# A change to a kernel

A Trainium2 kernel in Tile. Each change is traced through the code before it is run; then its result is given, and at the end why.

## The inputs

From the reference program:

~~~python
kernel_name = 'mk_gps_d4_gnn_r16_1f8160'
~~~

The reference program's inputs, by name, type and shape:

~~~text
x: float32 [3125, 256]
src: int32 [50000]
dst: int32 [50000]
edge_weight: float32 [50000]
L0_gnn_W: float32 [256, 256]
L0_gnn_att_src: float32 [4, 64]
L0_gnn_att_dst: float32 [4, 64]
L0_gnn_bias: float32 [256]
L0_gnn_gamma: float32 [256]
L0_gnn_beta: float32 [256]
L0_mix_w_qkv: float32 [256, 768]
L0_mix_b_qkv: float32 [768]
L0_mix_kln_g: float32 [32]
L0_mix_kln_b: float32 [32]
L0_mix_vln_g: float32 [32]
L0_mix_vln_b: float32 [32]
L0_mix_w1: float32 [256, 256]
L0_mix_b1: float32 [256]
L0_mix_w2: float32 [256, 256]
L0_mix_b2: float32 [256]
L0_ffn_gate_w: float32 [256, 8]
L0_ffn_gate_b: float32 [8]
L0_ffn_W1: float32 [8, 256, 512]
L0_ffn_b1: float32 [8, 512]
L0_ffn_W2: float32 [8, 512, 256]
L0_ffn_b2: float32 [8, 256]
L1_gnn_c1_w1: float32 [256, 256]
L1_gnn_c1_b1: float32 [256]
L1_gnn_c1_w2: float32 [256, 256]
L1_gnn_c1_b2: float32 [256]
L1_gnn_c1_g: float32 [256]
L1_gnn_c1_b: float32 [256]
L1_gnn_bn1_g: float32 [256]
L1_gnn_bn1_b: float32 [256]
L1_gnn_c2_w1: float32 [256, 256]
L1_gnn_c2_b1: float32 [256]
L1_gnn_c2_w2: float32 [256, 256]
L1_gnn_c2_b2: float32 [256]
L1_gnn_c2_g: float32 [256]
L1_gnn_c2_b: float32 [256]
L1_gnn_bn2_g: float32 [256]
L1_gnn_bn2_b: float32 [256]
L1_mix_W_qkv: float32 [256, 384]
L1_mix_W_out: float32 [128, 256]
L1_mix_b_out: float32 [256]
L1_ffn_Wg: float32 [256, 8]
L1_ffn_bg: float32 [8]
L1_ffn_bias: float32 [8]
L1_ffn_W1: float32 [8, 256, 512]
L1_ffn_b1: float32 [8, 512]
L1_ffn_W2: float32 [8, 512, 256]
L1_ffn_b2: float32 [8, 256]
L2_gnn_W: float32 [256, 256]
L2_gnn_att_src: float32 [8, 32]
L2_gnn_att_dst: float32 [8, 32]
L2_gnn_bias: float32 [256]
L2_gnn_gamma: float32 [256]
L2_gnn_beta: float32 [256]
L2_mix_W_qkv: float32 [256, 768]
L2_mix_b_qkv: float32 [768]
L2_mix_W_out: float32 [256, 256]
L2_mix_b_out: float32 [256]
L2_ffn_attention_mask: float32 [8, 1, 1, 256]
L2_ffn_wr: float32 [256, 1]
L2_ffn_br: float32 [1]
L2_ffn_w1: float32 [256, 1024]
L2_ffn_b1: float32 [1024]
L2_ffn_w2: float32 [1024, 256]
L2_ffn_b2: float32 [256]
L3_gnn_W1: float32 [256, 512]
L3_gnn_b1: float32 [512]
L3_gnn_W2: float32 [512, 512]
L3_gnn_b2: float32 [512]
L3_gnn_W3: float32 [512, 256]
L3_gnn_b3: float32 [256]
L3_mix_wq: float32 [256, 256]
L3_mix_wk: float32 [256, 256]
L3_mix_wv: float32 [256, 256]
L3_mix_wo: float32 [256, 256]
L3_mix_bo: float32 [256]
L3_mix_ln_k_g: float32 [64]
L3_mix_ln_k_b: float32 [64]
L3_mix_ln_v_g: float32 [64]
L3_mix_ln_v_b: float32 [64]
L3_ffn_Wr: float32 [256, 8]
L3_ffn_br: float32 [8]
L3_ffn_ln_g: float32 [8, 256]
L3_ffn_ln_b: float32 [8, 256]
L3_ffn_W1: float32 [8, 256, 1024]
L3_ffn_b1: float32 [8, 1024]
L3_ffn_W2: float32 [8, 1024, 256]
L3_ffn_b2: float32 [8, 256]
~~~

## The kernel

This version passes the check below. Parts that the changes do not touch are left out, as marked.

~~~python
import math
from contextlib import ExitStack
import concourse.bass as bass
import concourse.tile as tile
from concourse import bass_isa, mybir
from concourse._compat import with_exitstack
from concourse.masks import make_identity
F32 = mybir.dt.float32
BF16 = mybir.dt.bfloat16
I32 = mybir.dt.int32
F32R = mybir.dt.float32r
AF = mybir.ActivationFunctionType
ALU = mybir.AluOpType
AX = mybir.AxisListType
ET = mybir.EngineType
PSUM = bass.MemoryType.PSUM
DRAM = bass.MemoryType.DRAM
P = 128
N = 3125
D = 256
NB = 25
NP = NB * P
LAST = N - (NB - 1) * P
BB = 5
E = 50000
EP, EC = 125, 400
NC = 391
NS = 416
G = 4
# ... lines 30 to 35 stand in the diff
QS = NS // 4
RS = 16
J = 16
NR = 40
HALF = 15
FIRST = 14
PAIRS = [(t, 2) for t in range(0, 24, 2)] + [(24, 1)]
RB = 4
FULL = 255.5
SUPER = [(s, min(512, NP - s)) for s in range(0, NP, 512)]
IN_RANGE = "a block is how many of 24 comparisons hold: 0..24"
EXPERT_RANGE = "an expert is how many of 7 comparisons hold: 0..7"
def bc(ap, shape):
    idx, full = [], []
    own = list(ap.shape)
    for n in shape:
        if n is None:
            idx.append(slice(None))
            full.append(own.pop(0))
        else:
            idx.append(None)
            full.append(n)
    assert not own
    return ap[tuple(idx)].to_broadcast(full)
class Net:
    def __init__(self, ctx, tc, a, out):
        self.tc, self.nc, self.a, self.out = tc, tc.nc, a, out
        nc = tc.nc
        self.c = c = ctx.enter_context(self.pool("const", 1))
        self.dram = ctx.enter_context(tc.tile_pool(name="dram", bufs=1, space=DRAM))
        self.ident = c.tile([P, P], F32, name="ident")
        make_identity(nc, self.ident)
        self.cols = c.tile([P, P], F32, name="cols")
        nc.gpsimd.iota(self.cols, pattern=[[1, P]], base=0, channel_multiplier=0,
                       allow_small_or_imprecise_dtypes=True)
        self.row = c.tile([P, 1], F32, name="row")
        nc.gpsimd.iota(self.row, pattern=[[0, 1]], base=0, channel_multiplier=1,
                       allow_small_or_imprecise_dtypes=True)
        self.before = c.tile([P, P], F32, name="before")
        nc.vector.tensor_scalar(self.before, self.cols, self.row, None, op0=ALU.is_lt)
        self.earlier = c.tile([P, P], F32, name="earlier")
        nc.vector.tensor_scalar(self.earlier, self.cols, self.row, None, op0=ALU.is_gt)
        self.real = c.tile([P, 1], F32, name="real")
        nc.vector.tensor_scalar(self.real, self.row, float(LAST), None, op0=ALU.is_lt)
        self.low = c.tile([P, NE, NE], F32, name="low")
        nc.gpsimd.iota(self.low, pattern=[[1, NE], [-1, NE]], base=0, channel_multiplier=0,
                       allow_small_or_imprecise_dtypes=True)
        nc.vector.tensor_scalar(self.low, self.low, 0.0, None, op0=ALU.is_gt)
# ... lines 84 to 89 stand in the diff
        nc.vector.memset(self.ones3, 1.0)
        self.eps = c.tile([P, 1], F32, name="eps")
        nc.vector.memset(self.eps, EPS)
        self.back = self.dram.tile([2 * NP + ES * P, D], F32, name="back")
        self.turns = c.tile([P, NB, 2], F32, name="turns")
        nc.gpsimd.iota(self.turns, pattern=[[1, NB], [NB, 2]], base=1, channel_multiplier=0,
                       allow_small_or_imprecise_dtypes=True)
        self.x = c.tile([P, NB, D], F32, name="x")
    def load_x(self):
        for b in range(0, NB, BB):
            self.nc.sync.dma_start(self.x[:, b:b + BB, :],
                                   self.a["x"][b * P:(b + BB) * P].rearrange("(t p) f -> p t f", p=P))
    def pool(self, name, bufs, space=None, side=None):
        more = {} if space is None else dict(space=space)
        return self.tc.tile_pool(name=name, bufs=bufs, side=side, reuse_waits="tile", **more)
    def weight(self, pool, name):
        w = self.a[name]
        t = pool.tile([P, w.shape[0] // P, w.shape[1]], F32, name=name)
        self.nc.sync.dma_start(t, w.rearrange("(k p) f -> p k f", p=P))
        return t
    def plain(self, pool, name):
        w = self.a[name]
        t = pool.tile(list(w.shape), F32, name=name)
        self.nc.sync.dma_start(t, w)
        return t
    def rows(self, pool, name):
        w = self.a[name]
        n = w.shape[-1]
        t = pool.tile([P, n], F32, name=name + "_rows")
        self.nc.sync.dma_start(t, bass.AP(tensor=w.tensor, offset=w.offset, ap=[[0, P], [1, n]]))
        return t
    def edges(self):
        nc, tc, c = self.nc, self.tc, self.ec
        self.src = c.tile([P, NS], I32, name="src")
        self.dl = c.tile([P, NS], F32, name="dl")
        self.ew = c.tile([P, NS], F32, name="ew")
        self.blk = c.tile([1, NS], I32, name="blk")
# ... lines 127 to 134 left out
        with self.pool("edge", 1, side="right") as p:
# ... lines 136 to 138 left out
            flat = self.a["dst"].rearrange("p c -> (p c)")
            nc.scalar.dma_start(nxt[:EP - 1], flat[1:1 + (EP - 1) * EC].rearrange("(p c) -> p c", c=EC))
# ... lines 141 to 170 left out
            with tc.If(unsorted > 0):
                half = self.dram.tile([E, 4], F32, name="half")
                self.sort_by(rec, P, "low", half)
                with self.pool("again", 1) as ap:
# ... lines 175 to 177 left out
    def slots(self, then):
        nc, tc, listed = self.nc, self.tc, self.listed
        with self.pool("slot", 1, side="right") as p, self.pool("slot_ps", 1, PSUM) as ps:
# ... lines 181 to 195 left out
            nc.vector.tensor_tensor(k, fli[:, 1, :], fli[:, 0, :], ALU.subtract)
# ... lines 197 to 203 left out
            first, block = sb[:, 0, :NC], sb[:, 1, :NC]
# ... lines 205 to 208 left out
            nc.vector.tensor_copy(firsts, first)
# ... lines 210 to 222 left out
            nc.vector.tensor_tensor(b, t, sfb[:, 0, :], ALU.subtract)
            nc.vector.tensor_tensor(b, b, sfb[:, 1, :], ALU.add)
            nc.vector.tensor_scalar(b, b, float(NB - 1), None, op0=ALU.min)
            low = p.tile([n, 4], F32, name="low")
            nc.vector.tensor_scalar(low, t, sb[:, 0, NC:NC + 1], FAR, op0=ALU.is_ge, op1=ALU.mult)
            nc.vector.scalar_tensor_tensor(low, b, float(P), low, op0=ALU.mult, op1=ALU.add)
# ... lines 229 to 234 left out
            for i in range(4):
                nc.vector.tensor_scalar(rows[:, 1, i, :], gv[:, i, :, 1], low[:, i:i + 1], float(P),
                                        op0=ALU.subtract, op1=ALU.min)
# ... lines 238 to 253 left out
    def runs(self, ps, dl, b):
        nc, tc, n = self.nc, self.tc, QS
        with self.pool("run", 1, side="right") as p:
            marks = p.tile([n, 4, 5, P], F32, name="marks")
            reset, pen, later, earlier, firsts = (marks[:, :, i] for i in range(5))
            before = p.tile([n, 4, P], F32, name="before")
            nc.vector.tensor_scalar(before, dl, 0.0, None, op0=ALU.is_lt)
            after = p.tile([n, 4, P], F32, name="after")
# ... lines 262 to 280 left out
            nc.vector.tensor_tensor(firsts, later, reset, ALU.subtract)
# ... lines 282 to 296 left out
            first, last = fl[0:1, 0, :], fl[0:1, 1, :]
            whole, joined = (p.tile([1, NS + 1], F32, name=x) for x in ("whole", "joined"))
            nc.vector.memset(joined, 1.0)
            nc.vector.tensor_tensor(joined[:, 1:NS], first[:, 1:], last[:, :NS - 1], ALU.not_equal)
            nc.vector.tensor_tensor(whole[:, :NS], first, last, ALU.not_equal)
# ... lines 302 to 325 left out
    def sort_by(self, rec, nk, what, to):
        nc, tc = self.nc, self.tc
        with self.pool("so", 1) as p, self.pool("so2", 2) as p2, \
# ... lines 329 to 331 left out
            if what == "low":
# ... lines 333 to 342 left out
            after = p.tile([P, P], F32, name="after")
# ... lines 344 to 351 left out
            first = p.tile([P, nk], F32, name="first")
            nc.vector.tensor_tensor_scan(first, all_, zero[:, :nk], 0.0, ALU.add, ALU.add)
            nc.vector.tensor_sub(first, first, all_)
            nc.vector.tensor_tensor(first[:EP], first[:EP], q[:EP, 1, :], ALU.add)
            nc.vector.tensor_scalar(first, first, -1.0, None, op0=ALU.add)
            at = p.tile([EP, EC], F32, name="at")
            nc.vector.memset(at, 0.0)
            for b in range(nk):
# ... lines 360 to 362 left out
                nc.vector.tensor_tensor_scan(place, oh, zero[:EP], first[:EP, b:b + 1], ALU.add, ALU.add)
# ... lines 364 to 391 left out
    def normed(self, out, x, mv, rs, i):
        self.nc.vector.tensor_scalar(out, x, mv[:, i, 0:1], rs[:, i:i + 1], op0=ALU.subtract, op1=ALU.mult)
# ... lines 394 to 406 left out
    def three(self, row, out, left, parts, name):
        nc = self.nc
        for k in range(3):
            v = left if k else row
            nc.vector.tensor_copy(parts[:, k, :], v)
            if k < 2:
                nc.vector.tensor_tensor(left, v, parts[:, k, :], ALU.subtract)
# ... lines 414 to 429 left out
    def feat(self, q, xT, s, n, w, f0, more=()):
        nc = self.nc
        mm = [(w[:, k, f0:f0 + P], xT[:, k, s:s + n]) for k in range(w.shape[1])] + list(more)
        for i, (l, r) in enumerate(mm):
            nc.tensor.matmul(q, l, r, start=(i == 0), stop=(i == len(mm) - 1))
    def norm_group(self, p, ps, b, keep_xn=False, each=None, turn=True):
# ... lines 436 to 450 left out
    def norm_x(self, ps=None, **how):
        with self.pool("ln", 2) as p, ExitStack() as own:
            if ps is None:
                ps = own.enter_context(self.pool("ln_ps", 3, PSUM))
            for b in range(0, NB, BB):
                self.norm_group(p, ps, b, **how)
# ... lines 457 to 459 left out
    def blocks_of(self, t, n, engine):
        _, values = self.nc.values_load_multi_w_load_instructions(
# ... lines 462 to 468 left out
    def one_hot(self, pool, g, cols=None, **more):
        oh = pool.tile([P, G, P], F32, name="oh", **more)
# ... lines 471 to 475 left out
    def kept(self, pool, kept, g, n, dtype, name, **more):
        oh = pool.tile([P, n, P], dtype, name=name, **more)
# ... lines 478 to 484 left out
    def gather_sum(self, pool, ps, table, w, agg, weighted=False, ahead=7, steps=None, again=False):
        nc = self.nc
        sums = {}
        n = 1024 // w
        for g in range(NS // G):
# ... lines 490 to 495 left out
            if again:
# ... lines 497 to 506 left out
            if g:
                self.add_group(agg, g - 1, sums.pop(g - 1))
            sums[g] = self.sum_group(ps, oh, msg, w)
# ... lines 510 to 512 left out
        self.add_group(agg, g, sums.pop(g))
# ... lines 514 to 537 left out
    def gat_head(self, pool, ln, ps, pre, H, weights, al, room=None, ahead=None, **how):
# ... lines 539 to 542 left out
        for b in range(0, NB, BB):
            if ahead is not None:
                ahead(b)
            self.norm_group(ln, ps, b, **how)
# ... lines 547 to 558 left out
    def gat(self, pool, pre, H, tiny, side, ring, deg=None, after=None, head=None):
# ... lines 560 to 562 left out
        agg = pool.tile([P, NB, W], F32, name="agg")
# ... lines 564 to 573 left out
        with self.pool("once", 1) as op:
            left = op.tile([P, NB, 2, H], F32, name="left")
            nc.vector.tensor_copy(left, al.rearrange("p s t h -> p t s h"))
            for i in range(3):
                nc.vector.tensor_copy(dm3[..., i], left)
                if i < 2:
                    nc.vector.tensor_tensor(left, left, dm3[..., i], ALU.subtract)
        dmf = dm3.rearrange("p t s h k -> p (t s h k)")
        n = J // 2
        M = J * H
# ... lines 584 to 586 left out
        with ExitStack() as own:
# ... lines 588 to 598 left out
            flat = chain.rearrange("o i x -> o (i x)")
            borders = flat[:, 1:1 + 2 * X].rearrange("o (i h c) -> o i c h", i=2, c=C2)[:, :, :J]
# ... lines 601 to 630 left out
            def chain_of(b):
# ... lines 632 to 656 left out
                over = rp.tile([1, 2, J, H], F32, name="over")
                nc.vector.tensor_tensor(over, reached, joined.rearrange("o i h j -> o i j h"), ALU.add)
                nc.scalar.copy(carry, final)
                q = mm()
                for i in range(2):
                    nc.tensor.matmul(q[:M, i:i + 1], over[:, i].rearrange("o j h -> o (j h)"), self.ones[0:1, 0:1],
# ... lines 663 to 686 left out
                nc.vector.tensor_tensor(z, zs[:, 0], zs[:, 1], ALU.subtract)
# ... lines 688 to 710 left out
            def sums(g):
# ... lines 712 to 733 left out
            for b in range(2):
# ... lines 735 to 737 left out
                if b == 0:
                    for _ in chain_of(b):
                        pass
            for g in range(ng):
# ... lines 742 to 745 left out
                sums(g)
# ... lines 747 to 761 left out
            for _ in steps:
# ... lines 763 to 765 left out
    def gat_last(self, pool, ep, agg, heads, al, htab, H, tiny, pre, deg, after):
# ... lines 767 to 777 left out
        nc.vector.tensor_tensor(m, agg[:, :, D + H + 1:], m, ALU.subtract)
        nc.vector.tensor_tensor(m, m, al[:, 1], ALU.add)
        nc.vector.scalar_tensor_tensor(m, m, 0.2, m, op0=ALU.mult, op1=ALU.max)
        nc.vector.tensor_tensor(ws, al[:, 0], al[:, 1], ALU.add)
        nc.vector.scalar_tensor_tensor(ws, ws, 0.2, ws, op0=ALU.mult, op1=ALU.max)
        nc.vector.tensor_tensor(ws, ws, m, ALU.subtract)
        nc.scalar.activation(ws, ws, AF.Exp)
        if tiny:
            nc.vector.scalar_tensor_tensor(part, agg[:, :, D:D + H], tiny, ws, op0=ALU.add, op1=ALU.add)
        else:
            nc.vector.tensor_tensor(part, agg[:, :, D:D + H], ws, ALU.add)
        nc.vector.reciprocal(part, part)
        nc.vector.tensor_tensor(ws, ws, part, ALU.mult)
        self.gat_end(pool, agg, heads, htab, H, own, part, ws, gamma, after)
    def gat_end(self, pool, agg, heads, htab, H, rooms, part, ws, gamma, after):
        nc = self.nc
        C = D // H
        then, between = after() if after is not None else (None, None)
        between = between or (lambda: None)
        for b in range(0, NB, BB):
            s = slice(b, b + BB)
            own = rooms[:, b // BB % rooms.shape[1]]
            nc.sync.dma_start(own, htab[b * P:(b + BB) * P, :D].rearrange("(t p) f -> p t f", p=P))
            oh = own.rearrange("p t (h c) -> p t h c", h=H)
            few = BB if H == 4 else 2
            for t in range(few):
                for h in range(H):
                    nc.scalar.mul(oh[:, t, h, :], oh[:, t, h, :], ws[:, b + t, h:h + 1])
            if few < BB:
                nc.vector.tensor_tensor(oh[:, few:], oh[:, few:], bc(ws[:, b + few:b + BB], [None, None, None, C]),
                                        ALU.mult)
            nc.vector.tensor_tensor(heads[:, s], heads[:, s], bc(part[:, s], [None, None, None, C]), ALU.mult)
            o = agg[:, s, :D]
            between()
            nc.vector.tensor_tensor(o, o, own, ALU.add)
            mv, rs = self.stats(pool, lambda i: agg[:, b + i, :D], BB, "gat")
            off = pool.tile([P, BB], F32, name="off")
            nc.vector.scalar_tensor_tensor(off, mv[:, :, 0], -1.0, rs, op0=ALU.mult, op1=ALU.mult)
            for i in range(BB):
                nc.scalar.activation(o[:, i, :], o[:, i, :], AF.Identity, bias=off[:, i:i + 1], scale=rs[:, i:i + 1])
            between()
            nc.vector.tensor_tensor(o, o, bc(gamma, [None, BB, None]), ALU.mult)
            between()
            nc.vector.tensor_tensor(self.x[:, s], self.x[:, s], o, ALU.add)
            between()
            if then is not None:
                then(b)
    def add_rows(self, pool, *names):
        nc = self.nc
        s = self.rows(pool, names[0])
        for n in names[1:]:
            nc.vector.tensor_add(s, s, self.rows(pool, n))
        for b in range(0, NB, BB):
            nc.vector.tensor_tensor(self.x[:, b:b + BB], self.x[:, b:b + BB], bc(s, [None, BB, None]), ALU.add)
            yield
    def add_x(self, t, q):
        self.nc.vector.tensor_tensor(self.x[:, t, :], self.x[:, t, :], q, ALU.add)
    def centre(self, pool, w, c):
        nc = self.nc
        v = w.rearrange("p k (h c) -> p k h c", c=c)
        m = pool.tile(list(v.shape[:3]), F32, name="cm")
        nc.vector.tensor_reduce(m, v, axis=AX.X, op=ALU.add)
        nc.vector.tensor_scalar(m, m, -1.0 / c, None, op0=ALU.mult)
        nc.vector.tensor_tensor(v, v, bc(m, [None, None, None, c]), ALU.add)
    def turned(self, pool, ps, w, n, name):
        nc = self.nc
        t = pool.tile([P, n, D], F32, name=name)
        for j in range(n):
            q = ps.tile([P, 512], F32, name="mm")
            for k in range(2):
                nc.tensor.transpose(q[:, k * P:(k + 1) * P], w[:, k, j * P:(j + 1) * P], self.ident)
            nc.scalar.copy(t[:, j, :], q[:, :D])
        return t
    def through(self, pool, ps, wT, bd, w, own=False):
        nc, n = self.nc, wT.shape[1]
        aT = pool.tile([P, n, D], F32, name="aT")
        for j in range(n):
            q = ps.tile([P, 512], F32, name="mm")[:, :D]
            nc.tensor.matmul(q, bd[:, j, :], wT[:, j, :], start=True, stop=True)
            nc.scalar.copy(aT[:, j, :], q)
            if own:
                at = aT[:, j, j * P:(j + 1) * P]
                nc.vector.tensor_tensor(at, at, self.ident, ALU.add)
        m = pool.tile([P, 2, w.shape[2]], F32, name="through")
# ... lines 862 to 867 left out
    def key_values(self, mw, mp, ps, w, bias, gb, hc, bd, nb=BB, apart=False, bufs=2):
# ... lines 869 to 873 left out
        sums = ps.tile([P, 512], F32, name="acc", bufs=1)
        acc = sums[:, :D].rearrange("p (k f) -> p k f", k=2)
# ... lines 876 to 882 left out
        nc.tensor.matmul(sums, self.ones[0:1, :], zero, start=True, stop=False)
        tot = sums[0:2, D:]
# ... lines 885 to 923 left out
        if apart:
            for k in range(2):
                nc.tensor.matmul(tot, picks[:, k:k + 2], every[:, k * D:(k + 1) * D], start=False, stop=False)
            nc.tensor.matmul(sums, self.ones[0:1, :], zero, start=False, stop=True)
# ... lines 928 to 931 left out
        nc.vector.tensor_scalar(top, self.ones[0:2], self.row[0:2], None, op0=ALU.subtract)
# ... lines 933 to 944 left out
        nc.vector.tensor_scalar(nbv, bv, float(N), None, op0=ALU.mult)
# ... lines 946 to 962 left out
        ps = own.enter_context(self.pool("mix_ps", 2, PSUM))
# ... lines 964 to 1050 left out
        ps = own.enter_context(self.pool("mix_ps", 2, PSUM))
# ... lines 1052 to 1163 left out
        mp = own.enter_context(self.pool("mix2", 2))
        mz = own.enter_context(self.pool("mix1", 1))
        pre = "L3_mix_"
        w, wo = self.weight(mw, pre + "wqkv"), self.weight(mw, pre + "wo")
        gb = [self.plain(mw, pre + n) for n in ("ln_k_g", "ln_k_b")] + [self.rows(mw, pre + n) for n in ("ln_v_g", "ln_v_b")]
        bd = mw.tile([P, 2, P], F32, name="bd")
        def steps():
            yield from self.add_rows(mz, "L3_gnn_b3", pre + "bo")
            wT = self.turned(mz, ps, w, 2, "wT")
            yield from self.key_values(mz, mp, ps, w, None, gb, 64, bd, nb=1, apart=True)
            m = self.through(mz, ps, wT, bd, wo)
            yield
            for t in range(NB):
                q = ps.tile([P, 512], F32, name="mm")[:, :D]
                self.tok(q, self.xT, t, m)
                self.add_x(t, q)
                yield
        return steps()
    def split3(self, pool, src, n, name):
        nc = self.nc
        f = n // P
        v = pool.tile([P, f], F32, name="spv")
        nc.sync.dma_start(v, src.rearrange("(p f) -> p f", p=P))
        parts = pool.tile([P, 3, f], BF16, name="sp3")
        for k in range(3):
            nc.vector.tensor_copy(parts[:, k, :], v)
            if k < 2:
                nc.vector.tensor_tensor(v, v, parts[:, k, :], ALU.subtract)
        out = self.dram.tile([3, n], BF16, name=name)
        nc.sync.dma_start(out.rearrange("k (p f) -> p k f", p=P), parts)
        return out
    def mixture(self, whole, pre, names, kind, gate, gate_b, H, act, twice=False, affine=None):
        nc, tc, a = self.nc, self.tc, self.a
        w1n, b1n, w2n, b2n = (pre + n for n in names)
        nh, nq = H // P, H // 512
        p = whole.enter_context(self.pool("mo", 1, side="right"))
        takes, puts = (p.tile([P, ES], I32, name=n) for n in ("takes", "puts"))
# ... lines 1201 to 1208 stand in the diff
        tab = self.dram.tile([NP, D], F32, name=pre + "rows")
        has = {}
        def begin(own, ps=None):
            r1 = own.enter_context(self.pool("ro", 1, side="right"))
            r = own.enter_context(self.pool("ro2", 2, side="right"))
            few = ps
            if ps is None:
                few = own.enter_context(self.pool("ro_ps", 1, PSUM))
                ps = own.enter_context(self.pool("ro_ps2", 2, PSUM))
            places = r1.tile([P, NB, 2, P], BF16, name="places")
            blocks = r1.tile([P, NB, 2], BF16, name="blocks")
            colsb = r1.tile([P, P], BF16, name="colsb")
            nc.vector.tensor_copy(colsb, self.cols)
            slot, void = (r1.tile([P, ES], F32, name=n) for n in ("slot", "void"))
            for t, step, base, row in ((slot, 1, 0, 0), (void, P, 2 * NP + P, 1)):
                nc.gpsimd.iota(t, pattern=[[step, ES]], base=base, channel_multiplier=row,
                               allow_small_or_imprecise_dtypes=True)
            wg = self.weight(r1, gate)
            bg = self.rows(r1, gate_b[0])
            for nm in gate_b[1:]:
                nc.vector.tensor_add(bg, bg, self.rows(r1, nm))
            has["now"] = r1, r, few, ps, wg, bg, places, blocks, colsb, slot, void
        def route(b):
            r1, r, few, ps, wg, bg, places, blocks, colsb, slot, void = has["now"]
            mv, rs = self.stats(r, lambda i: self.x[:, b + i, :], BB, "ln")
            q = few.tile([P, 512], F32, name="mm")[:, :BB * NE].rearrange("p (i e) -> p i e", e=NE)
            rows = r.tile([P, BB, D], F32, name="rows")
            xn = r.tile([P, BB, D], F32, name="xn") if twice else rows
            off = None if twice else self.shift(r, mv, rs, "lnoff")
            for i in range(BB):
                if twice:
                    self.normed(xn[:, i, :], self.x[:, b + i, :], mv, rs, i)
                else:
                    self.normed_by_act(xn[:, i, :], self.x[:, b + i, :], off, rs, i)
            yield
            for i in range(BB):
                xg = r.tile([P, 2, P], F32, name="xg", bufs=4)
                self.to_T(ps, xn[:, i, :], xg)
                self.tok(q[:, i, :], xg, 0, wg)
            if twice:
                mv, rs = self.stats(r, lambda i: xn[:, i, :], BB, "l2")
                for i in range(BB):
                    self.normed(rows[:, i, :], xn[:, i, :], mv, rs, i)
            nc.sync.dma_start(tab[b * P:(b + BB) * P].rearrange("(t p) f -> p t f", p=P), rows)
            lg = r.tile([P, BB, NE], F32, name="lg")
            nc.vector.tensor_tensor(lg, q, bc(bg, [None, BB, None]), ALU.add)
            c = self.exps(r, lg)
            if kind == "chosen":
                sel = self.top2(r, r1, lg)
            else:
                self.over_sum(r, c)
                sel = self.top2(r, r1, c)
            if b + BB == NB:
                nc.vector.tensor_scalar(sel[:, BB - 1, :], sel[:, BB - 1, :], self.real, None, op0=ALU.mult)
            nc.vector.tensor_mul(c, c, sel)
            if kind != "plain":
                self.over_sum(r, c, guard=b + BB == NB)
            yield
            q = few.tile([P, 512], F32, name="mm" if few is ps else "rk")[:, :2 * BB * NE].rearrange(
                "p (k i e) -> p k i e", k=2, e=NE)
            selr = sel.rearrange("p i e -> p (i e)")
# ... lines 1270 to 1279 stand in the diff
            nc.vector.tensor_reduce(last, pos, axis=AX.X, op=ALU.max)
            both = r.tile([P, BB], F32, name="both")
            nc.vector.tensor_reduce(both, pos, axis=AX.X, op=ALU.add)
            nc.vector.tensor_tensor(at[:, :, 0], both, last, ALU.subtract)
            nc.vector.tensor_copy(at[:, :, 1], last)
            ids, of = (r.tile([P, BB, 2], I32, name=n) for n in ("ids", "of"))
            nc.vector.tensor_scalar(ids, at, -1.0, None, op0=ALU.add)
            nc.vector.tensor_scalar(of, ids, 7, None, op0=ALU.logical_shift_right)
            nc.vector.tensor_copy(blocks[:, b:b + BB, :], of)
# ... lines 1289 to 1295 stand in the diff
            nc.vector.tensor_reduce(cw[:, b:b + BB, 1], pos, axis=AX.X, op=ALU.add)
            nc.vector.tensor_tensor(c, c, pos, ALU.subtract)
            nc.vector.tensor_reduce(cw[:, b:b + BB, 0], c, axis=AX.X, op=ALU.add)
            if b + BB < NB:
# ... lines 1300 to 1306 stand in the diff
            nc.vector.memset(zero, 0.0)
            nc.vector.tensor_tensor_scan(st, nf, zero, 0.0, ALU.add, ALU.add)
            nc.vector.tensor_copy(used, st[0:1, NE - 1:])
            nc.vector.tensor_sub(st, st, nf)
            ex, st0, t = (r1.tile([P, ES], F32, name=n) for n in ("ex", "st0", "stt"))
            nc.vector.memset(ex, 0.0)
            nc.vector.memset(st0, 0.0)
            for e in range(1, NE):
                s = st[:, e:e + 1]
                nc.vector.scalar_tensor_tensor(ex, slot, s, ex, op0=ALU.is_ge, op1=ALU.add)
                nc.vector.tensor_scalar(t, slot, s, s, op0=ALU.is_ge, op1=ALU.mult)
                nc.vector.tensor_tensor(st0, st0, t, ALU.max)
            nc.vector.tensor_copy(exi, ex[0:1])
            nc.vector.tensor_sub(slot, slot, st0)
            block = r1.tile([P, ES], BF16, name="block")
            nc.vector.scalar_tensor_tensor(block, ex, float(NB), slot, op0=ALU.mult, op1=ALU.add)
            q = few.tile([P, 512], F32, name="mm" if few is ps else "rk")[:, :2 * ES]
            for c in range(0, NB, BB):
                is_at = r.tile([P, BB, 2, ES], BF16, name="is_at")
                nc.vector.tensor_tensor(is_at, bc(blocks[:, c:c + BB, :], [None, None, None, ES]),
                                        bc(block, [None, BB, 2, None]), ALU.is_equal)
                v = r.tile([P, BB, 2, 2, ES], BF16, name="v")
                nc.scalar.activation(v[:, :, :, 0, :], is_at, AF.Copy, scale=self.row)
                nc.vector.tensor_tensor(v[:, :, :, 1, :], is_at, bc(self.turns[:, c:c + BB, :], [None, None, None, ES]),
                                        ALU.mult)
                for i in range(BB):
                    for k in range(2):
                        nc.tensor.matmul(q, places[:, c + i, k, :], v[:, i, k].rearrange("p a t -> p (a t)"),
                                         start=(c + i + k == 0), stop=(c + i + k == NB))
            got = r1.tile([P, 2, ES], F32, name="got")
            nc.vector.tensor_copy(got.rearrange("p a t -> p (a t)"), q)
            to, far = (r1.tile([P, ES], F32, name=n) for n in ("to", "far"))
            nc.vector.scalar_tensor_tensor(to, got[:, 1], float(P), got[:, 0], op0=ALU.mult, op1=ALU.add)
            nc.vector.tensor_scalar(far, to, float(NP + P), -float(NP), op0=ALU.is_ge, op1=ALU.mult)
            nc.vector.scalar_tensor_tensor(far, to, -float(P), far, op0=ALU.add, op1=ALU.add)
            nc.vector.tensor_scalar(takes, far, 0.0, None, op0=ALU.max)
            nc.vector.tensor_scalar(far, to, float(P), None, op0=ALU.is_lt)
            nc.vector.tensor_tensor(far, far, void, ALU.mult)
            nc.vector.tensor_tensor(to, to, far, ALU.add)
            nc.vector.tensor_scalar(puts, to, -float(P), None, op0=ALU.add)
        def rest():
            wp = whole.enter_context(self.pool("ew", 1))
            w2 = wp.tile([P, NE, nh * D], F32, name="w2")
            for e in range(NE):
# ... lines 1351 to 1355 left out
            b2 = lp.tile([3, NE * D], BF16, name="b2")
            nc.sync.dma_start(b2, b2d)
            with self.pool("sl3", 3) as s3, self.pool("sl2", 2) as s2, \
# ... lines 1359 to 1361 left out
                def load(t):
                    more = (ET.DVE,) if affine is not None else ()
                    e = nc.values_load(exi[0:1, t:t + 1], engines=(ET.PE, ET.SP) + more, min_val=0,
                                       max_val=NE - 1, skip_runtime_bounds_check_because=EXPERT_RANGE)
                    xr = s3.tile([P, D], F32, name="xr", bufs=5)
                    nc.gpsimd.indirect_dma_start(
                        out=xr, out_offset=None, in_=tab,
# ... lines 1369 to 1384 left out
                def first(t):
# ... lines 1386 to 1414 left out
                def each(lo, hi):
                    for t in range(lo, hi + 2):
                        if t < hi:
                            load(t)
                        if lo <= t - 1 < hi:
                            first(t - 1)
# ... lines 1421 to 1423 left out
                more = nc.values_load(used[0:1, 0:1], min_val=0, max_val=ES,
                                      skip_runtime_bounds_check_because="eight parts of 2 * 3125 rows in blocks of 128")
                with tc.If(more > ES_MOST, preferred_fallthrough_block=False):
# ... lines 1427 to 1443 left out
    def exps(self, pool, lg):
# ... lines 1445 to 1448 left out
        nc.vector.tensor_tensor(e, lg, bc(m, [None, None, n]), ALU.subtract)
# ... lines 1450 to 1461 left out
    def top2(self, pool, once, v):
# ... lines 1463 to 1468 left out
        nc.vector.tensor_tensor(eq, eq, bc(self.low, [None, nb, None, None]), ALU.mult)
# ... lines 1470 to 1474 left out
    def layer0(self):
        with ExitStack() as whole:
            rest = []
            def after():
# ... lines 1479 to 1483 left out
                return lambda b: all(True for _ in route(b)), None
# ... lines 1485 to 1506 left out
    def conv_head(self, pool, ps, i, src, ahead=None):
        nc = self.nc
        pre = f"L1_gnn_c{i}_"
# ... lines 1510 to 1512 left out
        tab = self.dram.tile([NP, D], F32, name=pre + "tab")
        agg = pool.tile([P, NB, D], F32, name="agg")
        for b in range(0, NB, BB):
            if ahead is not None:
                ahead(b)
            for t in range(b, b + BB):
                q = ps.tile([P, 512], F32, name="mm")[:, :D]
                self.tok(q, src, t, w1, bias=b1)
                nc.scalar.activation(agg[:, t, :], q, AF.Relu)
            nc.sync.dma_start(tab[b * P:(b + BB) * P].rearrange("(t p) f -> p t f", p=P), agg[:, b:b + BB, :])
            if b:
                nc.vector.memset(agg[:, b - BB:b, :], 0.0)
        nc.vector.memset(agg[:, b:, :], 0.0)
        return tab, agg, w2, b2, g, be
    def conv_tail(self, pool, ps, agg, w2, b2, g, be, hT):
        nc = self.nc
        for s, n in SUPER:
            aT = pool.tile([P, 2, 512], F32, name="aT", bufs=1)
            for k in range(n // P):
                self.to_T(ps, agg[:, s // P + k, :], aT[:, :, k * P:(k + 1) * P])
            for c in range(2):
                q = ps.tile([P, 512], F32, name="mm")[:, :n]
                self.feat(q, aT, 0, n, w2, c * P)
                nc.scalar.activation(hT[:, c, s:s + n], q, AF.Identity, bias=b2[:, c:c + 1])
        sc, sh = self.batch_norm(pool, hT, g, be, "bn")
        self.relu_of(hT, sc, sh)
    def relu_of(self, hT, sc, sh):
        for s, n in SUPER:
            for k in range(2):
                self.nc.scalar.activation(hT[:, k, s:s + n], hT[:, k, s:s + n], AF.Relu, bias=sh[:, k:k + 1],
                                          scale=sc[:, k:k + 1])
    def layer1(self):
        nc, tc = self.nc, self.tc
        with self.pool("rooms", 1) as c, self.pool("gnn", 1) as gw, self.pool("gnn2", 2) as gp, \
                self.pool("mix", 1) as mw, self.pool("mix2", 2) as mp, \
                self.pool("ps1", 3, PSUM) as ps, ExitStack() as own:
            pool = Pools(gw, gp, CONV_ONE)
            sums = ps.tile([P, 3, P], F32, name="acc0", bufs=1)
# ... lines 1551 to 1561 stand in the diff
                for _ in more:
                    pass
            self.rooms = c.tile([P, NR, 2 * NB], BF16, name="rooms")
            self.run_blk = c.tile([1, NR], I32, name="run_blk")
            self.goes_on, self.begins = (c.tile([P, NR], F32, name=n) for n in ("goes_on", "begins"))
            self.unfit = c.tile([P, 3], F32, name="unfit")
            with self.pool("co", 3, side="right") as g, self.pool("ln", 2, side="right") as ln:
                def ahead(b):
                    self.combine(g, b)
                    self.norm_group(ln, ps, b)
                tab, agg, *rest = self.conv_head(pool, ps, 1, self.xT, ahead)
            with self.pool("sort", 1, side="right") as bp:
                with ExitStack() as inner:
                    loop(tab, agg, self.sorted_edges(bp, ps, inner, sums[:, 1, :]))
            with self.pool("res", 1, side="right") as hp:
                hT = hp.tile([P, 2, NP], F32, name="hT")
                self.conv_tail(pool, ps, agg, *rest, hT)
                sc, sh = self.batch_norm(pool, hT, self.plain(gw, "L1_gnn_bn1_g"), self.plain(gw, "L1_gnn_bn1_b"), "bn")
# ... lines 1580 to 1586 stand in the diff
            for _ in steps:
                pass
            sc, sh = self.batch_norm(pool, hT, self.plain(gw, "L1_gnn_bn2_g"), self.plain(gw, "L1_gnn_bn2_b"), "bn")
            for s, n in SUPER:
                for k in range(2):
                    h = hT[:, k, s:s + n]
                    nc.vector.scalar_tensor_tensor(h, h, sc[:, k:k + 1], self.xT[:, k, s:s + n], op0=ALU.mult,
                                                   op1=ALU.add)
                    nc.scalar.activation(h, h, AF.Relu, bias=sh[:, k:k + 1])
                for t in range(s // P, (s + n) // P):
                    q = ps.tile([P, 512], F32, name="mm")[:, :D]
                    for k in range(2):
                        nc.tensor.transpose(q[:, k * P:(k + 1) * P], hT[:, k, t * P:(t + 1) * P], self.ident)
                    self.add_x(t, q)
    def ffn1(self):
        with ExitStack() as whole:
            begin, route, rest = self.mixture(whole, "L1_ffn_", ("W1", "b1", "W2", "b2"), "chosen", "L1_ffn_Wg",
                                              ["L1_ffn_bg", "L1_ffn_bias"], 512, AF.Relu)
            self.routes(begin, route)
            rest()
    def routes(self, begin, route):
        with ExitStack() as head:
            begin(head)
            for b in range(0, NB, BB):
                for _ in route(b):
                    pass
    def layer2(self):
        with ExitStack() as whole:
            then = []
            def after():
                each, between, rest = self.ffn2(whole)
                then.append(rest)
                return each, between
            with self.pool("mix", 1) as mw:
                with self.pool("gnn", 1) as gw, self.pool("gnn2", 2) as gp:
                    self.gat(Pools(gw, gp, GAT_ONE), "L2_gnn_", 8, 0.0, lambda own: self.mix2(mw, own), 10, after=after)
            then[0]()
    def forward(self, w1, w2, b1, b2, hp, ps, units, put):
# ... lines 1625 to 1651 left out
    def ffn2(self, whole):
# ... lines 1653 to 1657 left out
        ps = whole.enter_context(self.pool("kept_ps", 4, PSUM))
# ... lines 1659 to 1667 left out
        def until(steps):
            for t0, n in PAIRS:
                if t0 < FIRST:
                    for _ in range(4 + n):
# ... lines 1672 to 1695 left out
        def rest():
# ... lines 1697 to 1701 left out
            with self.pool("rk", 1, side="right") as r, self.pool("rk2", 2, side="right") as r2, \
# ... lines 1703 to 1752 left out
                for _ in steps:
# ... lines 1754 to 1758 left out
                run = r.tile([P, 2, NB], F32, name="run")
                for k in range(2):
                    nc.vector.tensor_tensor_scan(run[:, k], t[:, k], one, 0.0, ALU.add, ALU.add)
                place = r.tile([P, NB], F32, name="place")
                nc.vector.tensor_tensor(place, run[:, 1], t[:, 1], ALU.subtract)
                nc.vector.tensor_tensor(place, place, q[:, 0], ALU.add)
                want = r.tile([P, 1], F32, name="want")
                nc.vector.tensor_scalar(want, run[:, 0, NB - 1:], -1.0, float(keep), op0=ALU.mult, op1=ALU.add)
# ... lines 1767 to 1777 left out
    def runs_of_slots(self, p, ps, at, slots):
# ... lines 1779 to 1790 left out
        first = p.tile([P, NB + 1], F32, name="first")
        nc.vector.tensor_copy(first, q[:, :NB + 1])
        n = p.tile([P, NB], F32, name="n")
        nc.vector.tensor_tensor(n, first[:, 1:], first[:, :NB], ALU.subtract)
        ni = p.tile([P, NB], I32, name="ni")
        nc.vector.tensor_scalar(ni, n, float(RS - 1), None, op0=ALU.add)
        nc.vector.tensor_scalar(ni, ni, RS.bit_length() - 1, None, op0=ALU.logical_shift_right)
        nc.vector.tensor_copy(n, ni)
# ... lines 1799 to 1804 left out
        nc.vector.tensor_tensor(start, start, n, ALU.subtract)
# ... lines 1806 to 1812 left out
        for of, to in ((start, s), (first[:, :NB], f), (first[:, 1:], e)):
            nc.vector.tensor_tensor(m, le, bc(of, [None, NR, None]), ALU.mult)
            nc.vector.tensor_reduce(to, m, axis=AX.X, op=ALU.max)
        nc.vector.tensor_tensor(s, u, s, ALU.subtract)
        nc.vector.scalar_tensor_tensor(s, s, float(RS), f, op0=ALU.mult, op1=ALU.add)
        nc.vector.tensor_tensor(slots, e, s, ALU.subtract)
        nc.vector.tensor_scalar(s, s, float(NS), None, op0=ALU.min)
# ... lines 1820 to 1825 left out
    def sorted_edges(self, p, ps, own, cols):
# ... lines 1827 to 1829 left out
        M = NB * n
# ... lines 1831 to 1836 left out
        with self.pool("sort1", 1, side="right") as p1:
# ... lines 1838 to 1853 left out
            for u in range(NR):
                r = nc.values_load(at[0:1, u:u + 1], engines=(ET.Activation,), min_val=0, max_val=NS,
                                   skip_runtime_bounds_check_because="a slot's number, or that of the first behind them")
# ... lines 1857 to 1871 left out
        for i in range(NR // RB):
# ... lines 1873 to 1876 left out
            run = p.tile([P, M], BF16, name="run")
            nc.vector.tensor_tensor_scan(run, kf, ohf, 0.0, ALU.mult, ALU.add)
            yield
            for m0 in range(0, M, 400):
                q = ps.tile([P, 512], F32, name="mm")[:, :400]
                own = slice(m0, m0 + 400)
                nc.tensor.matmul(q, ones, run[:, own], start=True, stop=False)
                nc.tensor.matmul(q, less, ohf[:, own], start=False, stop=True)
                nc.vector.tensor_tensor(run[:, own], q, ohf[:, own], ALU.mult)
            yield
            q = ps.tile([P, 512], F32, name="mm")[:, :n]
            for k in range(NB):
                nc.tensor.matmul(q, ident, run[:, k * n:(k + 1) * n], start=(k == 0), stop=(k == NB - 1))
# ... lines 1890 to 1909 left out
    def counts(self, p, ps, cols):
# ... lines 1911 to 1915 left out
        over = p.tile([P, NR, 7], F32, name="over")
# ... lines 1917 to 1923 left out
        for u in range(NR):
            T = p.tile([P, NB, P], BF16, name="T", bufs=2)
            on = p.tile([P, P], BF16, name="on", bufs=2)
            nc.scalar.mul(on, ident, self.goes_on[:, u:u + 1])
            for h0, h1 in ((0, H), (H, NB)):
# ... lines 1929 to 1936 left out
                for k0 in range(h0, h1, 4):
# ... lines 1938 to 1944 left out
                    nc.scalar.activation(T[:, k0:k0 + n, :], q.rearrange("p (k d) -> p k d", d=P), AF.Copy,
                                         accum_out=over[:, u, k0 // 4:k0 // 4 + 1])
# ... lines 1947 to 1950 left out
        nc.vector.tensor_reduce(most, over.rearrange("p u i -> p (u i)"), axis=AX.X, op=ALU.max)
# ... lines 1952 to 1957 left out
    def dense3(self, begin, route):
# ... lines 1959 to 1961 left out
        with self.pool("dense", 1) as gw, self.pool("counted", 6) as ap, self.pool("ps3", 3, PSUM) as ps, \
# ... lines 1963 to 1969 left out
            def two(v, hi, lo):
                nc.scalar.copy(hi, v)
                nc.vector.tensor_tensor(lo, v, hi, ALU.subtract)
            xns = {}
            def first(p, ps, b, xn):
# ... lines 1975 to 1978 left out
            with ExitStack() as own, self.pool("ln", 2) as lp:
                steps = self.later(own, ps)
                for g in range(NB // BB):
                    self.norm_group(lp, ps, g * BB, each=first, turn=False)
                    for _ in range((6, 6, 6, 18, 0)[g]):
# ... lines 1984 to 2011 left out
            with self.pool("dense2", 2) as gp, self.pool("mix", 1) as mw, ExitStack() as own:
# ... lines 2013 to 2031 left out
                for d in range(NB + 2):
                    if d - 2 == HALF:
                        for _ in steps:
# ... lines 2035 to 2038 left out
                    if d < NB:
                        zs[d] = product(ha, d)
                        for _ in range(5):
# ... lines 2042 to 2090 left out
            with ExitStack() as head:
# ... lines 2092 to 2100 left out
                for r in routes:
                    for _ in r:
                        pass
    def gcn3(self):
        nc, tc = self.nc, self.tc
        with self.pool("gnn", 1) as gw, self.pool("gnn2", 2) as gp:
# ... lines 2107 to 2113 left out
            agg = gw.tile([P, NB, 512], F32, name="agg")
            flat = agg.rearrange("p t f -> p (t f)")
            half = flat[:, :NB * D].rearrange("p (t f) -> p t f", f=D)
            def first(p, ps, b, xn):
                nc.vector.tensor_tensor(half[:, b:b + BB, :], xn, bc(di[:, b:b + BB], [None, None, D]), ALU.mult)
                store(0, b, BB, half[:, b:b + BB, :])
            self.norm_x(each=first)
            with self.pool("ps3", 2, PSUM) as ps, self.pool("mix", 1) as mw, \
# ... lines 2122 to 2160 left out
                for _ in steps:
# ... lines 2162 to 2165 left out
    def layer3(self):
        nc, tc = self.nc, self.tc
        with ExitStack() as whole:
            begin, route, rest = self.mixture(whole, "L3_ffn_", ("W1", "b1", "W2", "b2"), "again", "L3_ffn_Wr",
# ... lines 2170 to 2173 left out
            with tc.If(unfit > 0, preferred_fallthrough_block=False) as cmp:
                with ExitStack() as own, self.pool("last_ps", 3, PSUM) as ps:
                    for _ in self.later(own, ps):
# ... lines 2177 to 2194 left out
class Pools:
    def __init__(self, long, short, names):
        self.long, self.short, self.names = long, short, names
    def tile(self, shape, dtype, name, **more):
        long = name in self.names or name.startswith("L")
        return (self.long if long else self.short).tile(shape, dtype, name=name, **more)
@with_exitstack
def tile_gps(ctx: ExitStack, tc: tile.TileContext, a: dict, out: bass.AP):
# ... lines 2203 to 2223 left out
    for _ in last:
        pass
    net.store()
def laid_out(inputs):
# ... lines 2228 to 2259 left out
    for l in (0, 1, 3):
        b = a[f"L{l}_ffn_b1"]
        a[f"L{l}_ffn_b1"] = b.reshape(NE, -1, P).transpose(0, 2, 1).reshape(NE * P, -1)
# ... lines 2263 to 2280 left out
~~~

## The check

Each version is built for the chip and then run in the instruction-level simulator with its race detector on. The run must end, and the outputs must be finite and agree with the reference within bounds. A version can fail by a data race, a semaphore race, a deadlock, NaN or inf, wrong values, a read of memory that it has not written, or a refusal by the build. The simulator fills memory that was never written with NaN and refuses most reads of bytes that still belong to an earlier tile. Tile gives a tile its slot at its first write; tiles of one tag take their slots in the order in which the code first writes them, while other ready work may be reordered; a deadlock over slots is found when the kernel is built.

## Change 1, to the kernel above

~~~diff
--- before.py
+++ after.py
@@ -30,6 +30,7 @@
 NE = 8
 ES = 56
 ES_MOST = 54
+SPREAD = 98
 EPS = 1e-5
 FAR = 1e6
 LOW = -1e30
@@ -84,6 +85,10 @@
         self.first = c.tile([P, NE], F32, name="first")
         nc.gpsimd.iota(self.first, pattern=[[NP, NE]], base=1, channel_multiplier=0,
                        allow_small_or_imprecise_dtypes=True)
+        within = c.tile([P, NE, BB + 1], F32, name="within")
+        nc.vector.memset(within, 1.0)
+        nc.vector.memset(within[:, :, 0], 0.0)
+        self.within = within.rearrange("p e i -> p (e i)")
         self.ones = c.tile([P, P], F32, name="ones")
         nc.vector.memset(self.ones, 1.0)
         self.ones3 = c.tile([3, P], BF16, name="ones3")
@@ -1201,8 +1206,9 @@
         exi = p.tile([1, ES], I32, name="exi")
         used = p.tile([1, 1], I32, name="used")
         cw = self.cw
-        run = p.tile([P, NE], F32, name="run")
-        nc.vector.memset(run, 0.0)
+        prior = p.tile([P, NE, BB + 1], F32, name="prior")
+        nc.vector.tensor_copy(prior[:, :, 0], self.first)
+        run = prior[:, :, BB]
         if affine is not None:
             lg, lb = (self.plain(p, pre + n) for n in affine)
         b2d = self.split3(p, a[b2n].rearrange("e h -> (e h)"), NE * D, pre + "b2_3")
@@ -1270,10 +1276,12 @@
             nc.tensor.matmul(q[:, 0].rearrange("p i e -> p (i e)"), self.earlier, selr, start=True, stop=True)
             nc.tensor.matmul(q[:, 1].rearrange("p i e -> p (i e)"), self.ones, selr, start=True, stop=True)
             pos = r.tile([P, BB, NE], F32, name="pos")
-            for i in range(BB):
-                nc.vector.tensor_tensor(pos[:, i, :], q[:, 0, i, :], run, ALU.add)
-                nc.vector.tensor_tensor(run, run, q[:, 1, i, :], ALU.add)
-            nc.vector.tensor_tensor(pos, pos, bc(self.first, [None, BB, None]), ALU.add)
+            if b:
+                nc.vector.tensor_copy(prior[:, :, 0], run)
+            nc.vector.tensor_copy(prior[:, :, 1:], q[:, 1].rearrange("p i e -> p e i"))
+            flat = prior.rearrange("p e i -> p (e i)")
+            nc.vector.tensor_tensor_scan(flat, self.within, flat, 0.0, ALU.mult, ALU.add)
+            nc.vector.tensor_tensor(pos, q[:, 0], prior[:, :, :BB].rearrange("p e i -> p i e"), ALU.add)
             nc.vector.tensor_tensor(pos, pos, sel, ALU.mult)
             at = r.tile([P, BB, 2], F32, name="at")
             last = r.tile([P, BB], F32, name="last")
@@ -1289,7 +1297,7 @@
             nc.vector.tensor_scalar(ids, ids, P - 1, None, op0=ALU.bitwise_and)
             low = r.tile([P, BB, 2], BF16, name="low")
             nc.vector.tensor_copy(low, ids)
-            nc.vector.tensor_tensor(places[:, b:b + BB], bc(low, [None, None, None, P]), bc(colsb, [None, BB, 2, None]),
+            nc.gpsimd.tensor_tensor(places[:, b:b + BB], bc(low, [None, None, None, P]), bc(colsb, [None, BB, 2, None]),
                                     ALU.is_equal)
             nc.vector.tensor_tensor(pos, pos, bc(last, [None, None, NE]), ALU.is_equal)
             nc.vector.tensor_tensor(pos, pos, c, ALU.mult)
@@ -1300,7 +1308,7 @@
                 return
             yield
             ni = r1.tile([P, NE], I32, name="ni")
-            nc.vector.tensor_scalar(ni, run, 127.0, None, op0=ALU.add)
+            nc.vector.scalar_tensor_tensor(ni, run, 127.0, self.first, op0=ALU.add, op1=ALU.subtract)
             nc.vector.tensor_scalar(ni, ni, 7, None, op0=ALU.logical_shift_right)
             nf, zero, st = (r1.tile([P, NE], F32, name=n) for n in ("nf", "zero", "st"))
             nc.vector.tensor_copy(nf, ni)
@@ -1551,11 +1559,11 @@
             nc.scalar.copy(sums[:, 1, :], self.cols)
             nc.vector.tensor_scalar(sums[:, 2, :], self.cols, 1.0, None, op0=ALU.add)
             steps = self.mix1(mw, mp, ps, sums[:, 0, :])
-            def loop(tab, agg, more, over=80, **how):
+            def loop(tab, agg, more, **how):
                 def both():
                     for g in range(NS // G):
                         next(steps, None)
-                        for _ in range((g + 1) * 80 // over - g * 80 // over):
+                        for _ in range((g + 1) * 80 // SPREAD - g * 80 // SPREAD):
                             next(more, None)
                         yield
                 self.gather_sum(pool, ps, tab, D, agg, weighted=True, steps=both(), **how)
@@ -1580,7 +1588,7 @@
                 self.relu_of(hT, sc, sh)
                 tab, agg, *rest = self.conv_head(pool, ps, 2, hT)
             with self.pool("count", 1, side="right") as bp:
-                loop(tab, agg, self.counts(bp, ps, sums[:, 1:, :]), over=98, again=True)
+                loop(tab, agg, self.counts(bp, ps, sums[:, 1:, :]), again=True)
             hp = own.enter_context(self.pool("res", 1, side="right"))
             hT = hp.tile([P, 2, NP], F32, name="hT")
             self.conv_tail(pool, ps, agg, *rest, hT)
~~~

### Trace

1. Hunks in diff order.
 - Module constant `SPREAD = 98`.
 - A const tile `within` [128, 8, 6] F32, stored flat as `self.within` [128, 48].
 - In `mixture`, `run` [128, 8] gives way to `prior` [128, 8, 6]. Plane 0 is preset from `self.first`, and `run` is plane 5.
 - In `route`, five pairs of adds and one add of `self.first` become a copy, a PSUM copy, an in-place scan and one add.
 - `places` is compared on GpSimd instead of Vector.
 - `ni` subtracts `self.first`.
 - `loop` loses `over`. The first loop goes from 80 to 98 and the second stays at 98.

2. `SPREAD` is read inside `both()`, a function body that runs after the module is loaded, so the name exists. Both calls to `loop` are printed: one passes no `over`, and the other drops it and keeps `again=True`. No stray keyword reaches `gather_sum`.

3. Bytes of `within`. `nc.vector.memset(within, 1.0)` writes all 48 columns. `memset(within[:, :, 0], 0.0)` then rewrites columns 0, 6, 12, ..., 42. The two overlap, but they are tracked tile accesses and the semaphores are generated. The result per expert is 0,1,1,1,1,1. It lies in a bufs=1 const pool that stays open, so no later tile takes its bytes. Could the view kept as `self.within` be illegal? The three-axis tile is contiguous, so `p (e i)` is a plain run of 48 elements.

4. First contents of `prior`. `nc.vector.tensor_copy(prior[:, :, 0], self.first)` copies 8 values, NP*e+1: 1, 3201, 6401, ..., 22401. `self.first` is written by the iota in `__init__` just before. Columns 1..5 of each expert stay unwritten here. Are they read before being written? `run` is plane 5, and its first reader would be `tensor_copy(prior[:, :, 0], run)`, guarded by `if b:`. For b=0 it is skipped. Next, `prior[:, :, 1:]` (planes 1..5) is written from `q[:, 1]`, and only then does the scan read all 48 columns. No NaN bytes are met.

5. Shapes of the PSUM copy. `q` is `[:, :80]` viewed as `p k i e` with k=2, i=5, e=8. `q[:, 1].rearrange("p i e -> p e i")` is [128, 8, 5], and `prior[:, :, 1:]` is [128, 8, 5] with steps 6 and 1. It is a single fp32 PSUM input on Vector with an SBUF output, which is legal. Both matmuls into that bank are complete groups on disjoint columns, with `start=True, stop=True`. Nothing accumulates across them, so the second one clearing the bank's bits harms no data. The reads wait for their producers through tile tracking.

6. Scan semantics. The older call `tensor_tensor_scan(run, kf, ohf, 0.0, ALU.mult, ALU.add)` is the keep-flag form, state = data0*state + data1. Here data0 is `self.within` and data1 is `flat`.
 - Expert 0, b=0: column 0 gives 0*0+1 = 1. Columns 1..5 give 1+c0, 1+c0+c1, and so on up to 1+sum(c0..c4).
 - Expert 1, column 6: 0*state+3201 = 3201, so the state of expert 0 does not leak. All states are finite, so multiplying by 0 brings no NaN.
 - Last expert, column 42: 22401, and it ends at column 47.
 Every value is an integer below 2^24, so fp32 is exact.

7. Does writing over `flat` in place break the scan? Output and data1 are the same addresses at the same step, so element k is consumed before result k is stored. The recurrence uses the internal state rather than a reread of memory. The half-split danger of the 2-port modes belongs to single-source operations, and this one has two SBUF tensor inputs. Both start at partition 0, so the Trainium skill's hazard for VectorE inputs starting in different quadrants does not arise either.

8. Positions. `prior[:, :, :BB]` rearranged is [128, 5, 8]. Block i receives base + sum of the counts of blocks before i, plus `q[:, 0, i]`. The old code gave q0 + run before block i + first, with `run` starting at 0. They are identical: for i=0, b=0, e=1 both give q0+3201. The add has one PSUM input and one SBUF input, which is legal.

9. Middle and last trips. At b=5, plane 0 takes plane 5 of the previous trip (base + total so far) before planes 1..5 are overwritten. The order is copy, PSUM copy, scan in the code, with same-tile dependencies RAW and WAR among them. Source plane 5 and destination plane 0 are interleaved but disjoint. At b=20 the scan leaves first + total in `run`. Nothing writes `prior` between it and `ni`, since the generator continues to `ni` after one more yield.

10. `ni`. `(run + 127) - first` = total + 127, as before. For e=7 with total 800, run = 23201, and 23328-22401 = 927, shifted right by 7 gives 7 blocks. The output is I32 and the value integral, so conversion is exact. The remaining code sees `nf` unchanged.

11. Is `route` traced in more than one place for layer 3? `mixture` runs before the printed `tc.If(unfit > 0, ...)`. The lines holding the other branch are left out. A second run of `route` on the device would have been wrong with the old, once-cleared `run` too: it would have begun from a nonzero count. With only one branch executed, plane 0 still holds `first` at b=0. Interleaved generators keep the same order requirement between blocks as the old running sum.

12. GpSimd comparison. Operands: `places[:, b:b+5]` BF16 [128,5,2,128], `low` broadcast and `colsb` broadcast, all in SBUF. The Trainium skill's GPSIMD page bars PSUM only and lists TENSOR_TENSOR for the engine. It does not list `is_equal` by name, so a build refusal remains a small possibility. Values 0..127 are exact in BF16, and 0/1 are exact in the output. Three free dimensions match the three-dimensional patterns that Vector took.

13. Ordering around that move. `low` is written by Vector, read by GpSimd, and has two buffers. `colsb` is copied by Vector. `places` is read by TensorE in the last trip. These edges now cross engines, and Tile emits the waits. Each core writes its own 16 partitions and reads only those, so no neighbouring Pool instruction supplies another core's partitions here. Port sharing with Vector costs time only, because the lock is released when the instruction ends.

14. `loop`. There are 104 groups. The old first loop took one step of `more` per group, 104 in all. The new one takes 104*80//98 = 84, for example g=0: 80//98 = 0, g=1: 160//98 = 1. Does a shortfall leave `self.rooms` unfinished? The printed `for _ in more: pass` after `gather_sum` drains the generator, before `inner` and the "sort" pool close. Could a PSUM tile be held across a skipped step? The printed steps of `sorted_edges` read each `q` before their yield; lines 1890 to 1909 are left out. `sums[:, 1, :]` is not rewritten in the printed lines.

15. Space: `within` adds 192 bytes and `prior` about 160 per partition beyond the old `run`. The total cannot be formed from the printed lines, but growth is small.

16. Weighing: no certain fault follows from the printed lines. The riskiest new access is the scan over `prior`, whose planes 1..5 start unwritten. It is closed by `nc.vector.tensor_copy(prior[:, :, 1:], q[:, 1]...)` just before it. Remaining doubt lies in GpSimd accepting `is_equal` and in a few hundred bytes of space. The forecast is a pass.

Verdict before the run: it passes the check (chance of passing: 84 in 100).

### Result

The version was refused by the build.

~~~text
AssertionError: tensor_tensor on nc.gpsimd: is_equal with in0 dt.bfloat16, in1 dt.bfloat16 and out dt.bfloat16 has no Pool-engine datapath: with a floating-point out the Pool engine runs only pow, or add, subtract and mult on floating-point inputs (neuron-cc: NCC_IBIR766 "the Pool engine only supports pow/add/subtract/mult for float TensorTensor", or NCC_IXCG966 / NCC_IXCG083 when in0 is a 32- or 64-bit integer); use nc.vector.tensor_tensor
  line 829, in gat_end: then(b)
  line 1492, in <lambda>: return lambda b: all(True for _ in route(b)), None
  line 1492, in <genexpr>: return lambda b: all(True for _ in route(b)), None
  line 1300, in route: nc.gpsimd.tensor_tensor(places[:, b:b + BB], bc(low, [None, None, None, P]), bc(colsb, [None, BB, 2, None]),
~~~

## Trying a fix

Steps 12 and 16 of the trace left this open as a small doubt. The message names `tensor_tensor` on `nc.gpsimd` with `is_equal`, both inputs and the output in bfloat16: with a floating-point output the Pool engine takes only pow, add, subtract and mult. The line is the comparison into `places` in `route`, reached through `gat_end`; the hunk that turned `nc.vector` into `nc.gpsimd` set it off. A repair can put the comparison on an engine that has it. `places` must stay BF16, because `nc.tensor.matmul` takes it, so an integer output would need another tile and a cast. The message itself points to `nc.vector.tensor_tensor`, and the comparison into `is_at` already stands there. No other printed `nc.gpsimd` line is a `tensor_tensor`.

~~~diff
--- before.py
+++ after.py
@@ -1298,5 +1298,5 @@
             low = r.tile([P, BB, 2], BF16, name="low")
             nc.vector.tensor_copy(low, ids)
-            nc.gpsimd.tensor_tensor(places[:, b:b + BB], bc(low, [None, None, None, P]), bc(colsb, [None, BB, 2, None]),
+            nc.vector.tensor_tensor(places[:, b:b + BB], bc(low, [None, None, None, P]), bc(colsb, [None, BB, 2, None]),
                                     ALU.is_equal)
             nc.vector.tensor_tensor(pos, pos, bc(last, [None, None, NE]), ALU.is_equal)
~~~

The patched line is the one that the passing kernel had, with the same operands, so this refusal goes. The scan over `prior`, the changed `ni` and the 98 spread stay. The build stopped in `route`, so what follows is still untried: `ni` with two tensor inputs and an I32 output, and space for `within` (192 bytes) and `prior` (about 160 more per partition). Positions and counts recount the same as before, which outweighs these risks. Chance of passing: 88 in 100.

The patched version passed the check.

The run confirms that the refusal came from the engine of that one comparison, and that `prior`, the in-place scan, the changed `ni` and the 98 spread pass together; none was tested alone. The patched version was not run on a chip. The patch cures the fault for the check and gives up only the move of `places` to GpSimd. "`places` must stay BF16" is too strong: printed matmuls also take F32, as with `self.earlier`.

## Why change 1 failed

The rule that decides the case is about operation and dtype together, not about the engine's reach: on the Pool engine a `tensor_tensor` that writes floating-point values has no comparison. It comes from the message alone. Before the change the comparison ran on Vector, outside that rule. The assertion is raised by the call itself as the kernel is built, so no data, schedule or slot matters.

On a chip. The build refuses this version, so no program exists and nothing reaches a chip.

The trace in hindsight. Step 12 went wrong. It says the page "does not list `is_equal` by name, so a build refusal remains a small possibility", and step 16 then ranks the scan over `prior` as the riskiest access. The step had reached the right place, but it checked memory, shape and value range. It left the pair of operation and dtype open and weighed that gap as small. The page's worked example is an add, from which a comparison cannot be inferred, and no passing line of the printed kernel vouched for the new form.

The other counts hold: `prior` adds 160 bytes over `run`, the first loop calls `next(more, None)` 84 times against 104 before, and 927 shifted right by 7 gives 7. The refused build left the in-place scan of step 7 unsimulated. The patched version carries it unchanged and passed, so the simulator's check accepted it there.

To carry over. When an elementwise instruction moves to `nc.gpsimd`, check its ALU operation together with the input and output dtypes. By the message, a `tensor_tensor` with a floating-point output allows pow, or add, subtract and mult on floating-point inputs, and a comparison such as `is_equal` with such an output is refused; the message points to `nc.vector.tensor_tensor`.
